# A change to a kernel

A Trainium2 kernel in raw Bass. Each change is traced through the code before it is run; then its result is given, and at the end why.

## The inputs

From the reference program:

~~~python
kernel_name = 'mk_xattn_ffn_d2_seqx_r8_7f0c51'
~~~

The reference program's inputs, by name, type and shape:

~~~text
x: float32 [32, 128, 128]
ctx_1024: float32 [32, 77, 128]
mask_1x1xSxS2_ik0: int32 [1, 1, 128, 77]
L0_xattn_wq: float32 [1024, 128]
L0_xattn_wk: float32 [256, 128]
L0_xattn_wv: float32 [256, 128]
L0_xattn_wo: float32 [128, 1024]
L0_xattn_q_norm_w: float32 [64]
L0_xattn_k_norm_w: float32 [64]
L0_ffn_wg: float32 [8, 128]
L0_ffn_w1: float32 [8, 256, 128]
L0_ffn_w3: float32 [8, 256, 128]
L0_ffn_w2: float32 [8, 128, 256]
L1_xattn_w_q: float32 [128, 128]
L1_xattn_w_k: float32 [128, 128]
L1_xattn_w_v: float32 [128, 128]
L1_xattn_w_o: float32 [128, 128]
L1_ffn_wqkv: float32 [2, 128, 1536]
L1_ffn_q_scale: float32 [2, 64]
L1_ffn_k_scale: float32 [2, 64]
L1_ffn_wo: float32 [2, 512, 128]
L1_ffn_ln_g: float32 [2, 128]
L1_ffn_ln_b: float32 [2, 128]
L1_ffn_w1: float32 [2, 128, 682]
L1_ffn_b1: float32 [2, 682]
L1_ffn_w2: float32 [2, 341, 128]
L1_ffn_b2: float32 [2, 128]
~~~

## The kernel

This version passes the check below. Parts that the changes do not touch are left out, as marked.

~~~python
from contextlib import ExitStack
import numpy as np
import concourse.bass as bass
from concourse import mybir
F32 = mybir.dt.float32
F32R = mybir.dt.float32r
BF16 = mybir.dt.bfloat16
I32 = mybir.dt.int32
U32 = mybir.dt.uint32
ALU = mybir.AluOpType
ACT = mybir.ActivationFunctionType
AX = mybir.AxisListType
NB = 32
T = 128
D = 128
SK = 77
H0, HK0, DH0 = 16, 4, 64
NE, INTER = 8, 256
# ... lines 19 to 24 left out
GB = 4
# ... lines 26 to 31 left out
SEG = 2
NBS = NB // SEG
TB = NBS * T // 128
ROOM = NBS * T + 128
NT = TB * 2 + NE
YROWS = NT * 128
ZROWS = (NE * ROOM + 128 + 2047) // 2048 * 2048
class It:
    def __init__(self, i, phase, n, unroll, part):
        self.i, self.phase, self.n, self.unroll, self.part = i, phase, n, unroll, part
        self.static = type(i) is int
    def b(self, lag):
        if self.static and not 0 <= self.i - lag < self.n:
            return None
        return self.i - lag
    def m(self, lag, size):
        return (self.phase - lag) % size
    def seen(self, lag):
        return not self.static or self.i >= lag
    def upto(self, lag, base=0):
        last = min(self.i - lag, self.n - 1) if self.static else self.i - lag
        return last + base + 1
def pipeline(eng, n, lags, unroll, body, parts=None, between=None):
    assert lags % unroll == 0 and (n - lags) % unroll == 0
    ends = (parts or []) + [n]
    for i in range(lags):
        body(It(i, i % unroll, n, unroll, 0))
    for part, end in enumerate(ends):
        first = lags if part == 0 else ends[part - 1]
        assert (end - first) % unroll == 0
        if part > 0 and between is not None:
            between(part - 1)
        with eng.Fori(first, end - unroll + 1, unroll) as r:
            for u in range(unroll):
                body(It(r + u, u, n, unroll, part))
    for i in range(n, n + lags):
        body(It(i, i % unroll, n, unroll, len(ends) - 1))
    if between is not None:
        between(len(ends) - 1)
def past(b):
    return type(b) is not int or b >= 0
# ... lines 73 to 76 left out
def program(nc, out, x_in, ctx_in, mask_in, wq0_in, wkv0_in, wo0_in, nrm0_in, wg_in, w1e_in, w3e_in, w2e_in,
            l1_in, wqkv_in, qks_in, wol_in, lng_in, w1l_in, b1l_in, w2l_in,
            ident_in, band_in, rot_in, keyi_in, head_in):
    with ExitStack() as ctx:
# ... lines 81 to 84 left out
        def at(name, shape, dt=F32):
            size = 2 if dt == BF16 else 4
            for n in shape[1:]:
                size *= n
            t = nc.alloc_sbuf_tensor_at(name, shape, dt, offset=room[0])
            room[0] += (size + 31) // 32 * 32
            assert room[0] <= nc.sbuf_usable_end, name
            return t
        R = [ctx.enter_context(nc.psum_tensor(f"slot{i}", [128, 2, 512], F32)) for i in range(4)]
        def bank(k):
            return R[k // 2][:, k % 2, :]
        X = at("X", [128, NB, D])
# ... lines 97 to 100 left out
        ident = at("ident", [128, 128])
# ... lines 102 to 109 left out
        keyi = at("keyi", [128, GB, NE])
# ... lines 111 to 114 left out
        expert = at("expert", [128, NE])
        region = at("region", [128, NE])
        steps = at("steps", [128, NBS])
# ... lines 118 to 124 stand in the diff
        r_["id"] = at("r_id", [128, NB, 2])
        r_["oh"] = at("r_oh", [128, 4, 2, NE])
        r_["M"] = at("r_M", [128, 4, NE], BF16)
        r_["Ms"] = at("r_Ms", [128, SEG, NE], BF16)
        r_["red"] = at("r_red", [128, NE])
# ... lines 130 to 136 stand in the diff
        r_["dn"] = at("r_dn", [128, NB])
        h_ = {}
        h_["gt"] = at("h_gt", [128, NE, NBS])
# ... lines 140 to 142 left out
        h_["ge"] = at("h_ge", [128, NT, NE])
        h_["et"] = at("h_et", [128, NT])
        h_["gn"] = at("h_gn", [128, NT, NE])
        h_["st"] = at("h_st", [128, NT])
        h_["of"] = at("h_of", [128, NT])
        h_["ba"] = at("h_ba", [128, NT])
        table = {}
        h_["dx"] = at("h_dx", [128, SEG, NE])
        h_["eq"] = at("h_eq", [128, 2 * NBS, NE])
        h_["sh"] = at("h_sh", [128, 2 * NBS])
        for n in ("expert", "read"):
            table[n] = at("t_" + n, [128, SEG * NT], I32)
# ... lines 155 to 163 left out
        stage = at("stage", [128, 2, 2048])
# ... lines 165 to 219 left out
        c_ = {}
# ... lines 221 to 227 left out
        c_["kl"] = at("c_kl", [128, SK])
        c_["kb"] = [at(f"c_kb{p}", [128, 2, 4, SK], F32R) for p in "hl"]
        c_["vz"] = at("c_vz", [128, 4, 4, 4 * 40])
        c_["nm"] = at("c_nm", [128, 16])
        c_["p"] = at("c_p", [128, 2, 16, SK])
        c_["rcT"] = at("c_rcT", [128, 128])
        c_["pT"] = at("c_pT", [128, 16, 128])
        c_["oT"] = at("c_oT", [128, 2, 128])
# ... lines 236 to 257 left out
        f["xn"] = at("f_xn", [128, GB, 128])
# ... lines 259 to 263 left out
        xs = [nc.dram_tensor(f"routed{h}", (ZROWS, D), F32, kind="Internal").ap() for h in range(SEG)]
        ys = nc.dram_tensor("answers", (SEG * YROWS, D), F32, kind="Internal").ap()
        made = {}
        def S(name):
            if name not in made:
                made[name] = sem(name)
            return made[name]
        def load(e):
            def laid(dst, src, done):
                names = "abcd"[:len(dst.shape) - 1]
                e.dma_start(dst[:].rearrange(f"p {' '.join(names)} -> p ({' '.join(names)})"), src).then_inc(S(done), 16)
            half = NB // 2 * D
            e.dma_start(stage[:, 0, 0:1024], wq0_in).then_inc(S("stage0_in"), 16)
            e.dma_start(stage[:, 1, 0:512], wkv0_in).then_inc(S("stage1_in"), 16)
            e.dma_start(X[:, 0:NB // 2, :], x_in[:, 0:half].rearrange("p (b d) -> p b d", d=D)).then_inc(S("x0_in"), 16)
            for dst, src in ((ident, ident_in), (band, band_in), (mask, mask_in), (nrm0, nrm0_in), (wg, wg_in)):
                laid(dst, src, "const_in")
            laid(ctx_sb, ctx_in, "ctx_in")
            e.dma_start(X[:, NB // 2:NB, :], x_in[:, half:2 * half].rearrange("p (b d) -> p b d", d=D)).then_inc(S("x1_in"), 16)
            for dst, src in ((wo0, wo0_in), (head, head_in), (keyi, keyi_in), (l1, l1_in), (wol, wol_in), (w2l, w2l_in),
                             (lng, lng_in), (b1l, b1l_in), (rot, rot_in), (qks, qks_in), (w2e, w2e_in)):
# ... lines 285 to 295 stand in the diff
        def split_act(e):
            for n, (dst, w) in enumerate(((wq0[0][:], 1024), (wkv0[0][:], 512))):
                e.wait_ge(S(f"stage{n}_in"), 16)
                e.activation(dst, stage[:, n, 0:w], ACT.Copy).then_inc(S("high"), 1)
            e.wait_ge(S("const_in"), 16 * N_CONST)
            e.activation(identb[:], ident[:], ACT.Copy).then_inc(S("high"), 1)
# ... lines 302 to 305 left out
        def staged_experts(n):
            return stage[:, n, :].rearrange("p (a b) -> p a b", b=INTER)
        def split_expert_act(e, n):
            e.wait_ge(S(f"stage{n}_in"), 32)
            e.activation(half_of_experts(w13[0], n), staged_experts(n), ACT.Copy).then_inc(S("high"), 1)
        def split_expert_dve(e, n):
            e.wait_ge(S("high"), 7 + n + 1)
            e.tensor_tensor(half_of_experts(w13[1], n), staged_experts(n), half_of_experts(w13[0], n).bitcast(F32),
                            ALU.subtract).then_inc(S("split"), 1)
        def split_dve(e):
# ... lines 316 to 322 left out
            for n, ((hi, lo), w) in enumerate(((wq0, 1024), (wkv0, 512))):
                e.wait_ge(S("high"), n + 1)
                e.tensor_tensor(lo[:], stage[:, n, 0:w], hi[:].bitcast(F32), ALU.subtract).then_inc(S("split"), 1)
# ... lines 326 to 334 left out
        def first_stats(e, n):
            b = n * ST
            e.wait_ge(S(f"x{2 * b // NB}_in"), 16)
            for u in range(ST):
                e.bn_stats(st[:, u, :], X[:, b + u, :]).then_inc(S("stat0"), 1)
# ... lines 340 to 367 left out
        A_PART = 24
        def a_tensor(e):
            e.wait_ge(S("split"), 2)
            e.wait_ge(S("const"), 4)
            e.wait_ge(S("counted"), 9)
            def logits(b):
                e.wait_ge(S("r_v"), count(b, 2, 4))
                e.matmul(R[1][:, 1, 128:128 + NE], r_["xT"][:], wg[:], start=True, stop=True).then_inc(S("r_p"), 1)
            def body(it):
                b = it.b(2)
                if b is not None:
                    if it.seen(4):
                        e.wait_ge(S("ac_oTe"), it.upto(4))
                    if it.static:
# ... lines 382 to 384 left out
                    for c in range(8):
                        mm = e.transpose(R[1][:, c // 4, 128 * (c % 4):128 * (c % 4) + 128],
                                         a["q"][:, 128 * c:128 * c + 128], ident[:])
                    mm.then_inc(S("a_qT"), 1)
                b = it.b(1)
                if b is not None:
# ... lines 391 to 393 left out
                    if it.static:
# ... lines 395 to 406 left out
                if b is not None:
                    for half, slot in ((0, 2), (1, 3)):
# ... lines 409 to 415 left out
                        for c in range(8):
                            h = 8 * half + 4 * (c // 4) + 2 * (c % 2) + c // 2 % 2
                            mm = e.transpose(R[slot][0:SK, c // 4, 128 * (c % 4):128 * (c % 4) + 128], a["p"][:, h, :], ident[:])
# ... lines 419 to 426 left out
                b5 = it.b(5)
                if b5 is not None:
                    if it.seen(2):
                        e.wait_ge(S("a_qTe"), it.upto(2))
# ... lines 431 to 437 stand in the diff
                    e.wait_ge(S("a_kTe"), count(b))
                    for half, slot in ((0, 2), (1, 3)):
# ... lines 440 to 445 left out
                        if half == 1 and b5 is not None:
                            logits(b5)
# ... lines 448 to 452 left out
                if b5 is not None:
                    if b is None:
                        logits(b5)
                    if it.m(5, 4) == 3:
                        e.wait_ge(S("r_M"), count(b5))
                        e.wait_ge(S("r_Ms"), count(b5))
                        e.wait_ge(S("r_v"), count(b5, 4, 4))
                        e.matmul(R[1][:, 1, 160:192], upper[:], r_["M"][:].rearrange("p a b -> p (a b)"), start=True, stop=False)
                        for j in range(GB):
                            for k in range(j):
                                e.matmul(R[1][:, 1, 160 + NE * j:168 + NE * j], onesb[:], r_["M"][:, k, :], start=False, stop=False)
                            mm = e.matmul(R[1][:, 1, 160 + NE * j:168 + NE * j], onesb[:], r_["Ms"][:, it.part, :],
                                          start=False, stop=(j == GB - 1))
                        mm.then_inc(S("r_pf"), 4)
                b = it.b(3)
                if b is not None:
                    if b5 is not None:
                        e.wait_ge(S("r_v"), count(b5, 4, 4))
                        if it.m(5, 4) == 3:
                            e.wait_ge(S("r_ps"), count(b5))
                    if it.seen(1):
                        e.wait_ge(S("ac_v"), it.upto(1))
                    if it.static:
# ... lines 476 to 492 left out
                if b is not None:
                    e.wait_ge(S("ac_xn"), count(b))
                    e.transpose(R[0][:, 1, 384:512], a["xn"][:, it.m(0, 2), :], ident[:]).then_inc(S("ac_xTp"), 1)
                b = it.b(1)
                if b is not None:
                    e.wait_ge(S("a_k"), count(b, 3, 3))
                    for c in range(4):
                        mm = e.transpose(R[0][:, 1, SK * c:SK * c + SK],
                                         a["kn"][0:SK, c, :, :].rearrange("p a b -> p (a b)"), ident[0:SK, 0:SK])
                    mm.then_inc(S("a_pj"), 1)
                b = it.b(4)
                if b is not None:
                    if it.seen(1):
                        e.wait_ge(S("a_ev"), nth(it.upto(1), 3, 3))
                    if it.static:
# ... lines 508 to 513 left out
                if it.static and it.i == 3:
                    e.wait_ge(S("late_in"), 16 * N_LATE)
            def totals(h):
                e.wait_ge(S("ac_oTe"), (A_PART - 3 if h == 0 else NB))
# ... lines 518 to 524 stand in the diff
                if b is not None:
                    e.wait_ge(S("a_qT"), count(b))
                    e.activation(a["qT"][:].rearrange("p (a c) t -> p a (c t)", a=2), R[1][:], ACT.Copy).then_inc(S("a_qTe"), 1)
                b = it.b(1)
                if b is not None:
                    e.wait_ge(S("a_pj"), count(b, 1, 3))
                    if past(b - 1):
# ... lines 532 to 539 left out
                if b is not None:
                    e.wait_ge(S("a_pj"), count(b, 2, 3))
                    if past(b - 1):
# ... lines 543 to 545 left out
                    if past(b - 1):
# ... lines 547 to 561 left out
                if it.static and 2 <= it.i <= 3:
                    split_expert_act(e, it.i - 2)
            pipeline(e, NB, 8, 4, body, [A_PART])
# ... lines 565 to 575 left out
        def layernorm(e, src, dst, b, m):
            return e.tensor_scalar(dst[:, m:m + 1, :], rows(src, b), mv[:, bass.ds(b, 1), 0:1].rearrange("p a b -> p (a b)"),
                                   rs[:, bass.ds(b, 1)], ALU.subtract, ALU.mult)
        def a_vector(e):
            e.wait_ge(S("rs"), 1)
            def largest(b, it, half, slot):
                s = R[slot][:, :, 0:4 * SK].rearrange("p a (j k) -> p a j k", k=SK)
                h = slice(8 * half, 8 * half + 8)
                e.wait_ge(S(("ac_Sa", "ac_Sb")[half]), count(b))
                e.tensor_reduce(a["mx"][:, h], s, AX.X, ALU.max, negate=True).then_inc(S(("ac_mxa", "ac_mxb")[half]), 1)
                e.wait_ge(S("a_rq"), count(b))
                e.wait_ge(S(("ac_mxa", "ac_mxb")[half]), count(b))
                e.tensor_tensor(a["nm"][:, h], a["mx"][:, h], a["rq"][:, it.m(2, 2), h], ALU.mult)\
                    .then_inc(S(("a_nma", "a_nmb")[half]), 1)
            def step(b, n):
                return (b - 3) * 8 + 4 * n
            def chosen(b):
                e.wait_ge(S("r_v"), count(b, 4, 4))
                e.tensor_copy(r_["id"][:, bass.ds(b - 3, GB), :], r_["ix"][:, :, 0:2]).then_inc(S("r_g"), 4)
                e.tensor_tensor(r_["dl"][:, bass.ds(b - 3, GB)], r_["mx"][:, :, 1], r_["mx"][:, :, 0], ALU.subtract)\
                    .then_inc(S("r_dl"), 4)
                e.wait_ge(S("r_g"), step(b, 1))
                e.tensor_tensor(r_["oh"][:].rearrange("p a b k -> p (a b) k"),
                                r_["id"][:, bass.ds(b - 3, GB), :].rearrange("p a b -> p (a b)").unsqueeze(2).to_broadcast([128, 2 * GB, NE]),
# ... lines 600 to 606 stand in the diff
                e.tensor_reduce(r_["red"][:], r_["M"][:].rearrange("p a b -> p b a"), AX.X, ALU.add).then_inc(S("r_g"), 4)
                e.wait_ge(S("r_ps"), count(b))
                for k in range(2):
                    i = e.tensor_tensor(r_["t"][:, :, k, :], r_["oh"][:, :, k, :], r_["pf"][:], ALU.mult)
                i.then_inc(S("r_g"), 4)
                e.wait_ge(S("r_g"), step(b, 3))
                e.tensor_tensor(r_["Ms"][:, h, :], r_["Ms"][:, h, :], r_["red"][:], ALU.add).then_inc(S("r_Ms"), 4)
# ... lines 614 to 620 stand in the diff
                e.wait_ge(S("r_n"), h + 1)
                e.tensor_tensor(w["gt"][:], R[1][:, 1, 192:192 + NE].unsqueeze(2).to_broadcast([128, NE, NBS]),
                                steps[:].unsqueeze(1).to_broadcast([128, NE, NBS]), ALU.is_gt).then_inc(S("r_nr"), 1)
                e.wait_ge(S("r_nr"), h + 1)
                e.tensor_reduce(w["nt"][:], w["gt"][:], AX.X, ALU.add).then_inc(S("h_"), 1)
# ... lines 626 to 628 left out
                e.tensor_reduce(w["cu"][:], w["cm"][:], AX.X, ALU.add).then_inc(S("h_"), 1)
                e.wait_ge(S("h_"), 9 * h + 3)
                e.tensor_tensor(w["ge"][:], tile[:].unsqueeze(2).to_broadcast([128, NT, NE]),
                                w["cu"][:].unsqueeze(1).to_broadcast([128, NT, NE]), ALU.is_ge).then_inc(S("h_"), 1)
                e.wait_ge(S("h_"), 9 * h + 4)
                e.tensor_reduce(w["et"][:], w["ge"][:], AX.X, ALU.add).then_inc(S("h_"), 1)
                e.tensor_tensor(w["gn"][:], w["ge"][:], w["nt"][:].unsqueeze(1).to_broadcast([128, NT, NE]), ALU.mult).then_inc(S("h_"), 1)
                e.wait_ge(S("h_"), 9 * h + 6)
                e.tensor_reduce(w["st"][:], w["gn"][:], AX.X, ALU.add).then_inc(S("h_"), 1)
                e.tensor_scalar(table["expert"][:, n], w["et"][:], float(NE - 1), None, ALU.min).then_inc(S("r_tab"), 1)
# ... lines 639 to 646 left out
                e.tensor_scalar(table["read"][:, n], w["ba"][:], float(NE * ROOM), None, ALU.min).then_inc(S("r_tab"), 1)
# ... lines 648 to 651 left out
            def answers(h):
                w = h_
                b = slice(NBS * h, NBS * h + NBS)
                flat2 = lambda t: t[:, b, :].rearrange("p a b -> p (a b)")
                e.wait_ge(S("h_dx"), 2 * h + 2)
                e.tensor_tensor(w["eq"][:], flat2(r_["id"]).unsqueeze(2).to_broadcast([128, 2 * NBS, NE]),
                                expert[:].unsqueeze(1).to_broadcast([128, 2 * NBS, NE]), ALU.is_equal).then_inc(S("r_w"), 1)
                e.wait_ge(S("r_w"), 4 * h + 1)
                e.tensor_tensor(w["eq"][:], w["eq"][:], w["dx"][:, h, :].unsqueeze(1).to_broadcast([128, 2 * NBS, NE]), ALU.mult)\
                    .then_inc(S("r_w"), 1)
                e.wait_ge(S("r_w"), 4 * h + 2)
                e.tensor_reduce(w["sh"][:], w["eq"][:], AX.X, ALU.add).then_inc(S("r_w"), 1)
                e.wait_ge(S("r_w"), 4 * h + 3)
                e.scalar_tensor_tensor(out=flat2(r_["pos"]), in0=w["sh"][:], scalar=float(h * YROWS), in1=flat2(r_["pr"]),
                                       op0=ALU.add, op1=ALU.add).then_inc(S("r_w"), 1)
            def sums(b, half):
                h = slice(8 * half, 8 * half + 8)
                e.wait_ge(S(("ac_expa", "ac_expb")[half]), count(b))
                e.tensor_reduce(a["sum"][:, h], a["p"][:, h, :], AX.X, ALU.add).then_inc(S("a_sum"), 1)
                e.wait_ge(S("a_sum"), count(b, 1 + 2 * half, 4))
                e.reciprocal(a["rc"][:, h], a["sum"][:, h]).then_inc(S("a_sum"), 1)
            def body(it):
                b = it.b(0)
                if b is not None:
                    layernorm(e, X, a["xn"], b, it.m(0, 2)).then_inc(S("ac_xn"), 1)
                b5 = it.b(5)
# ... lines 678 to 687 stand in the diff
                    e.tensor_copy(a["pT"][0:SK, 8:16, :].rearrange("p (a c) t -> p a (c t)", a=2), R[3][0:SK, :, :])\
                        .then_inc(S("ac_pTb"), 1)
                if b5 is not None:
                    e.wait_ge(S("r_p"), count(b5, 1, 2))
                    e.tensor_copy(r_["xT"][:], R[1][:, 1, 0:128]).then_inc(S("r_v"), 1)
                b = it.b(2)
                if b is not None:
                    largest(b, it, 0, 2)
                if b5 is not None:
                    e.wait_ge(S("r_p"), count(b5, 2, 2))
                    apart(e)
                    e.max(r_["mx"][:, m, :], R[1][:, 1, 128:128 + NE]).then_inc(S("r_v"), 1)
                    e.wait_ge(S("r_v"), count(b5, 3, 4))
                    apart(e)
# ... lines 702 to 708 stand in the diff
                    e.tensor_reduce(a["ssk"][0:SK, :], a["sqk"][0:SK, :].rearrange("p (h d) -> p h d", d=DH0),
                                    AX.X, ALU.add).then_inc(S("a_var"), 1)
# ... lines 711 to 714 left out
                    e.tensor_reduce(a["ssq"][:], a["sq"][:].rearrange("p (h d) -> p h d", d=DH0), AX.X, ALU.add)\
                        .then_inc(S("a_var"), 1)
                b = it.b(2)
                if b is not None:
                    largest(b, it, 1, 3)
                b = it.b(1)
                if b is not None:
                    e.wait_ge(S("a_var"), count(b, 3, 4))
                    if past(b - 1):
# ... lines 724 to 747 left out
                if b4 is not None:
                    e.wait_ge(S("ac_wo"), count(b4))
                    e.tensor_tensor(rows(X, b4), rows(X, b4), R[0][:, 0:1, 0:128], ALU.add).then_inc(S("ac_add"), 1)
# ... lines 751 to 755 left out
                if b4 is not None:
                    e.wait_ge(S("ac_add"), count(b4))
                    apart(e)
                    e.bn_stats(st[:, 0, :], rows(X, b4)).then_inc(S("ac_bn"), 1)
                    stats_tail(e, b4, S("ac_bn"), S("ac_ag"), S("ac_ve"))
                if it.static and it.i < NB // ST:
                    if it.i >= 2:
                        split_expert_dve(e, it.i - 2)
                    if it.i < NB // ST - 1:
# ... lines 765 to 771 stand in the diff
            e.tensor_scalar(r_["w"][:, 0, :], r_["dn"][:], 1.0, None, ALU.add).then_inc(S("r_w"), 1)
            e.wait_ge(S("r_w"), 9)
# ... lines 774 to 782 left out
        def root(e, b):
            apart(e)
            return e.tensor_tensor(rs[:, bass.ds(b, 1)], mv[:, bass.ds(b, 1), 1:2].rearrange("p a b -> p (a b)"),
                                   nhalf[:, 0:1], ALU.pow)
        def scatter(e, it, j, lag):
            b = it.b(lag)
            if b is not None:
# ... lines 790 to 803 stand in the diff
                    split_context(e, a, it, b)
                b = it.b(1)
                if b is not None:
                    e.wait_ge(S("a_ev"), count(b, 2, 3))
                    if past(b - 1):
# ... lines 809 to 813 left out
                    if past(b - 1):
# ... lines 815 to 824 left out
                if b is not None:
                    e.wait_ge(S("a_var"), count(b, 4, 4))
                    if past(b - 2):
# ... lines 828 to 833 left out
                if it.static and it.i < NB // ST - 1:
                    first_roots(e, it.i + 1)
# ... lines 836 to 842 stand in the diff
                e.wait_ge(S("a_pj"), count(it.i - 4, 2, 3))
            e.tensor_copy(t["c"][0][:, m:m + 1, :], rows(ctx_sb, b)).then_inc(S("ac_ch"), 1)
# ... lines 845 to 848 left out
        LAST = SEG * NT - 1
        def b_tensor(e):
            e.wait_ge(S("ac_add"), count(NB - 1))
            e.wait_ge(S("ac_xl"), count(NB - 1))
            e.wait_ge(S("a_kTe"), count(NB - 1))
# ... lines 854 to 859 stand in the diff
                    m = it.m(0, 4)
                    if past(b - 2):
                        e.wait_ge(S("b_xl"), count(b - 2))
                    e.wait_ge(S(f"b_x{m}"), 4 * (b - m) + 16)
                    e.transpose(bank(m % 2)[:, 0:128], t["x"][:, m, :], ident[:]).then_inc(S("b_T1"), 1)
# ... lines 865 to 871 stand in the diff
                    passes(e, bank(2 + q), [x[:, q, :] for x in t["xT"]],
                           [w[:, bass.ds(k, 1), :].rearrange("p a b -> p (a b)") for w in w13]).then_inc(S("b_H"), 1)
                b = it.b(2)
                if b is not None:
                    q = it.m(2, 2)
                    if past(b - 2):
                        e.wait_ge(S("b_gT"), count(b - 2))
                    e.wait_ge(S("b_g"), count(b))
                    for c in range(2):
                        mm = e.transpose(bank(4 + q)[:, 128 * c:128 * c + 128], t["g"][:, q, 128 * c:128 * c + 128], ident[:])
                    mm.then_inc(S("b_T2"), 1)
# ... lines 883 to 889 stand in the diff
                    for c in range(2):
# ... lines 891 to 897 stand in the diff
                b = it.b(0)
                if b is not None:
                    q = it.m(0, 2)
                    e.wait_ge(S("b_T1"), count(b))
                    if past(b - 2):
# ... lines 903 to 910 left out
                if b is not None:
                    q = it.m(2, 2)
                    if past(b - 2):
# ... lines 914 to 916 left out
            pipeline(e, SEG * NT, 4, 4, body)
        def b_vector(e):
            t = g_
            def body(it):
# ... lines 921 to 927 left out
                if b is not None:
                    q = it.m(1, 2)
                    if past(b - 2):
# ... lines 931 to 934 left out
                if b is not None:
                    m = it.m(3, 4)
                    e.wait_ge(S("b_Y"), count(b))
                    if past(b - 4):
                        e.wait_ge(S(f"b_out{m}"), 4 * (b - m))
                    e.tensor_copy(t["y"][:, m, :], bank(6 + m % 2)[:, 0:128]).then_inc(S("b_ye"), 1)
            pipeline(e, SEG * NT, 4, 4, body)
        def b_sync(e):
            t = g_
            def body(it):
                b = it.b(0)
                if b is not None:
                    m = it.m(0, 4)
                    k = e.value_load(table["read"][0:1, bass.ds(b, 1)], min_val=0, max_val=NE * ROOM)
                    if past(b - 4):
                        e.wait_ge(S("b_T1"), count(b - 4))
                    e.dma_start(t["x"][:, m, :], xs[it.part][bass.ds(k, 128), :]).then_inc(S(f"b_x{m}"), 16)
                b = it.b(8)
                if b is not None:
                    m = it.m(8, 4)
                    e.wait_ge(S("b_ye"), count(b))
                    e.dma_start(ys[bass.ds(b * 128, 128), :], t["y"][:, m, :]).then_inc(S(f"b_out{m}"), 16)
            def routed(h):
                if h < SEG:
                    e.wait_ge(S("r_tab"), 3 * h + 3)
                    for j in range(GB):
                        e.wait_ge(S(f"r_sc{j}"), 32 * (NBS // GB) * (h + 1))
            def between(part):
                if part + 1 < SEG:
                    routed(part + 1)
            routed(0)
            pipeline(e, SEG * NT, 8, 4, body, [NT], between)
        d_weights = ((0, slice(0, 1536), wqkv[0], 48), (1, slice(0, 1536), wqkv[1], 48),
                     (0, slice(0, 2 * HID), w1l[0], 64), (0, slice(2 * HID, 4 * HID), w1l[1], 64))
        def split_layers_act(e, n):
            half, cols, (hi, _), value = d_weights[n]
            e.wait_ge(S(f"stage{half}_in"), value)
            e.activation(hi[:], stage[:, half, cols], ACT.Copy).then_inc(S("high"), 1)
        def split_layers_dve(e, n):
            half, cols, (hi, lo), _ = d_weights[n]
            e.wait_ge(S("high"), 9 + n + 1)
            e.tensor_tensor(lo[:], stage[:, half, cols], hi[:].bitcast(F32), ALU.subtract).then_inc(S("split"), 1)
        def c_tensor(e):
            t = c_
# ... lines 979 to 981 left out
            def body(it):
                for half, slot in ((0, 2), (1, 3)):
                    b = it.b(5)
                    if b is not None:
# ... lines 986 to 992 left out
                        for k in range(8):
                            mm = e.transpose(R[1][0:SK, k // 4, 128 * (k % 4):128 * (k % 4) + 128],
                                             t["p"][:, it.m(5, 2), 8 * half + k, :], ident[:])
                        mm.then_inc(S(("ac_PTa", "ac_PTb")[half]), 1)
                    b = it.b(4)
                    if b is not None:
# ... lines 999 to 1009 left out
                        for n, (w, x) in enumerate(((1, 0), (0, 1), (0, 0))):
# ... lines 1011 to 1048 left out
                if b is not None:
                    e.wait_ge(S("ac_xn"), count(b, base=NB))
                    e.transpose(R[0][:, 1, 128:256], t["xn"][:, it.m(2, 2), :], ident[:]).then_inc(S("ac_xTp"), 1)
# ... lines 1052 to 1056 left out
            pipeline(e, NB, 8, 4, body)
        def c_scalar(e):
            t = c_
# ... lines 1060 to 1062 left out
            def body(it):
# ... lines 1064 to 1086 left out
                if it.static and 0 <= it.i <= 3:
                    split_layers_act(e, it.i)
            pipeline(e, NB, 8, 4, body)
        def c_vector(e):
            t = c_
# ... lines 1092 to 1094 left out
            def largest(b, half, slot):
                s = R[slot][:, :, 0:4 * SK].rearrange("p a (j k) -> p a j k", k=SK)
                e.wait_ge(S(("ac_Sa", "ac_Sb")[half]), count(b, base=NB))
                e.tensor_reduce(t["nm"][:, 8 * half:8 * half + 8], s, AX.X, ALU.max, negate=True)\
                    .then_inc(S(("ac_mxa", "ac_mxb")[half]), 1)
            def body(it):
                b = it.b(2)
# ... lines 1102 to 1107 stand in the diff
                    e.wait_ge(S(f"c_g{m}"), 8 * (b - m) + 32)
                    for k in range(2):
                        if k == 1:
                            e.wait_ge(S("c_mix"), count(b, 1, 2))
                        e.scalar_tensor_tensor(out=rows(X, b), in0=t["yg"][:, m, k:k + 1, :], scalar=r_["w"][:, k, bass.ds(b, 1)],
                                               in1=rows(X, b), op0=ALU.mult, op1=ALU.add).then_inc(S("c_mix"), 1)
                    e.wait_ge(S("c_mix"), count(b, 2, 2))
                    apart(e)
                    e.bn_stats(st[:, 1, :], rows(X, b)).then_inc(S("c_st"), 1)
                    e.wait_ge(S("c_st"), count(b, 1, 3))
                    apart(e)
# ... lines 1119 to 1128 stand in the diff
                    e.scalar_tensor_tensor(out=t["qT"][1][:, it.m(3, 2), :], in0=R[0][:, 0, 0:128], scalar=float(DH1) ** -0.5,
                                           in1=t["qT"][0][:, it.m(3, 2), :].bitcast(F32), op0=ALU.mult, op1=ALU.subtract)\
# ... lines 1131 to 1154 left out
                if b4 is not None:
                    e.tensor_tensor(rows(X, b4), rows(X, b4), R[0][:, 1:2, 256:384], ALU.add).then_inc(S("ac_add"), 1)
                if b4 is not None:
                    e.wait_ge(S("ac_add"), count(b4, base=NB))
                    apart(e)
                    e.bn_stats(st[:, 0, :], rows(X, b4)).then_inc(S("ac_bn"), 1)
                    stats_tail(e, b4, S("ac_bn"), S("ac_ag"), S("ac_ve"), base=NB)
                if it.static and 0 <= it.i <= 3:
                    split_layers_dve(e, it.i)
                if it.static and it.i in (1, 2):
# ... lines 1165 to 1167 left out
            pipeline(e, NB, 8, 4, body)
        def c_pool(e):
            e.wait_ge(S("r_w"), 8)
            for m in range(4):
                e.wait_ge(S(f"b_out{m}"), 16 * SEG * NT // 4)
            def body(it):
                b = it.b(0)
                if b is not None:
                    m = it.m(0, 4)
                    if past(b - 4):
                        e.wait_ge(S("c_mix"), count(b - 4, 2, 2))
                    apart(e)
                    e.tensor_copy(c_["gi"][:, m, :], r_["pos"][:, bass.ds(b, 1), :].rearrange("p a b -> p (a b)")).then_inc(S("c_gi"), 1)
                    e.wait_ge(S("c_gi"), count(b))
                    apart(e)
                    for k in range(2):
                        e.indirect_dma_start(c_["yg"][:, m, k, :], None, ys[:, :],
                                             bass.IndirectOffsetOnAxis(ap=c_["gi"][:, m, k:k + 1], axis=0)).then_inc(S(f"c_g{m}"), 16)
                b = it.b(1)
                if b is not None:
                    e.wait_ge(S("c_st"), count(b, 3, 3))
                    root(e, b).then_inc(S("c_rs"), 1)
                b = it.b(2)
                if b is not None:
                    m = it.m(2, 4)
                    if past(it.i - 6):
                        e.wait_ge(S("c_proj"), count(it.i - 6))
                    apart(e)
                    e.tensor_copy(c_["c"][:, m:m + 1, :], rows(ctx_sb, b)).then_inc(S("ac_ch"), 1)
# ... lines 1197 to 1200 left out
            pipeline(e, NB, 8, 4, body)
        def load_d(e):
            e.wait_ge(S("b_Y"), LAST + 1)
            e.dma_start(stage[:, 0, 0:1536], wqkv_in[:, 0:1536]).then_inc(S("stage0_in"), 16)
            e.dma_start(stage[:, 1, 0:1536], wqkv_in[:, 1536:3072]).then_inc(S("stage1_in"), 16)
            e.wait_ge(S("split"), 5)
            e.dma_start(stage[:, 0, 0:4 * HID], w1l_in).then_inc(S("stage0_in"), 16)
# ... lines 1208 to 1219 left out
        def da_tensor(e, l):
            t, B = d, NB * l
            da_start(e, l)
            e.wait_ge(S("split"), 8)
            e.wait_ge(S("d_con"), 7)
            def body(it):
                b = it.b(2)
                if b is not None:
                    x = [x[:, it.m(2, 2), :] for x in t["hT"]]
                    if past(b - 1):
                        e.wait_ge(S("d_rot"), count(b - 1, 3, 3, base=B))
                    if past(b - 1):
# ... lines 1232 to 1287 left out
                if b is not None:
                    e.wait_ge(S(f"d_z_{it.m(1, 4)}"), 8 * (b + B) + 32 - 8 * it.m(1, 4))
                    e.transpose(R[1][:, 0, 128:256], t["z"][:, it.m(1, 4), :], ident[:]).then_inc(S("d_zT"), 1)
# ... lines 1291 to 1344 left out
        def da_vector(e, l):
            t, B = d, NB * l
            da_start(e, l)
            def body(it):
# ... lines 1349 to 1355 left out
                    e.tensor_tensor(t["on"][:, it.m(5, 2), :].rearrange("p (a j k) -> p a j k", a=2, j=4), o[:, :, :, 0:64],
                                    rc.unsqueeze(3).to_broadcast([128, 2, 4, 64]), ALU.mult).then_inc(S("d_div"), 1)
                b = it.b(0)
                if b is not None and l == 0:
                    e.tensor_scalar(rows(Z, b), rows(X, b), mv[:, bass.ds(b, 1), 0:1].rearrange("p a b -> p (a b)"),
                                    rs[:, bass.ds(b, 1)], ALU.subtract, ALU.mult).then_inc(S("d_zn"), 1)
# ... lines 1362 to 1403 left out
                b5 = it.b(5)
                if b5 is not None:
                    e.wait_ge(S("d_wo"), count(b5, base=B))
                    e.tensor_tensor(rows(Z, b5), rows(Z, b5), R[1][:, 0:1, 0:128], ALU.add).then_inc(S("d_add"), 1)
# ... lines 1408 to 1432 left out
        def da_sync(e, l):
# ... lines 1434 to 1438 left out
            def body(it):
                b = it.b(0)
                if b is not None:
# ... lines 1442 to 1448 left out
                    e.dma_start(d["z"][:, m:m + 1, 0:64], Z[:, bass.ds(b, 1), 0:64]).then_inc(S(f"d_z_{m}"), 16)
                    e.dma_start(d["z"][1:128, m:m + 1, 64:128], Z[0:127, bass.ds(b, 1), 64:128]).then_inc(S(f"d_z_{m}"), 16)
                b = it.b(5)
                if b is not None:
                    s = S(f"d_h2_{it.m(5, 4)}")
                    e.wait_ge(S("d_add"), count(b, base=B))
                    e.dma_start(H2[:, bass.ds(b, 1), 0:64], Z[:, bass.ds(b, 1), 0:64]).then_inc(s, 16)
                    e.dma_start(H2[1:128, bass.ds(b, 1), 64:128], Z[0:127, bass.ds(b, 1), 64:128]).then_inc(s, 16)
# ... lines 1457 to 1533 left out
                            i = e.tensor_scalar(t["xn"][:, j:j + 1, :], rows(H2, bj),
                                                mv[:, bass.ds(bj, 1), 0:1].rearrange("p a b -> p (a b)"), rs[:, bass.ds(bj, 1)],
                                                ALU.subtract, ALU.mult)
# ... lines 1537 to 1562 left out
        def df_sync(e):
            def body(it):
                b = it.b(2)
                if b is not None:
                    m = it.m(2, 2)
                    e.wait_ge(S("f_o"), count(b))
                    e.dma_start(out[:, bass.ds(b * 512, 512)], f["o"][:, m, :]).then_inc(S(f"out{m}"), 16)
# ... lines 1570 to 1664 left out
def kernel(**inputs):
# ... lines 1666 to 1670 left out
    for name, value in laid.items():
        value = np.ascontiguousarray(value)
        arrays["in_" + name] = value
        args[name + "_in"] = nc.dram_tensor("in_" + name, value.shape, mybir.dt.from_np(value.dtype), kind="ExternalInput").ap()
# ... lines 1675 to 1678 left out
~~~

## The check

Each version is built for the chip and then run in the instruction-level simulator with its race detector on. The run must end, and the outputs must be finite and agree with the reference within bounds. A version can fail by a data race, a semaphore race, a deadlock, NaN or inf, wrong values, a read of memory that it has not written, or a refusal by the build. The simulator fills memory that was never written with NaN and refuses most reads of bytes that still belong to an earlier tile.

## Change 1, to the kernel above

~~~diff
--- before.py
+++ after.py
@@ -118,7 +118,7 @@
         order = at("order", [128, NE, NE])
         tile = at("tile", [128, NT])
         r_ = {}
-        r_["xn"] = at("r_xn", [128, 4, 128])
+        r_["xn"] = at("r_xn", [128, 2 * GB, 128])
         r_["xT"] = at("r_xT", [128, 128])
         r_["mx"] = at("r_mx", [128, 4, 8])
         r_["ix"] = at("r_ix", [128, 4, 8], U32)
@@ -130,7 +130,7 @@
         r_["pf"] = at("r_pf", [128, 4, NE])
         r_["t"] = at("r_t", [128, 4, 2, NE])
         r_["pr"] = at("r_pr", [128, NB, 2])
-        r_["ps"] = at("r_ps", [128, 4, 2], U32)
+        r_["ps"] = at("r_ps", [128, 2, GB, 2], U32)
         r_["pos"] = at("r_pos", [128, NB, 2], U32)
         r_["dl"] = at("r_dl", [128, NB])
         r_["w"] = at("r_w", [128, 2, NB])
@@ -285,11 +285,10 @@
                 laid(dst, src, "late_in")
             e.wait_ge(S("zeros"), 1)
             nothing = zero[:].unsqueeze(1).to_broadcast([128, ZROWS // 512, 512])
+            for n, src in enumerate((w1e_in, w3e_in)):
+                e.wait_ge(S("split"), n + 1)
+                e.dma_start(stage[:, n, :], src).then_inc(S(f"stage{n}_in"), 16)
             for h in range(SEG):
-                if h == 1:
-                    for n, src in enumerate((w1e_in, w3e_in)):
-                        e.wait_ge(S("split"), n + 1)
-                        e.dma_start(stage[:, n, :], src).then_inc(S(f"stage{n}_in"), 16)
                 e.dma_start(xs[h].rearrange("(p r) d -> p (r d)", p=128).rearrange("p (r d) -> p r d", d=512), nothing)\
                     .then_inc(S(f"cleared{h}"), 16)
         N_CONST, N_LATE = 5, 11
@@ -431,7 +430,7 @@
                     if it.static and it.seen(4):
                         e.wait_ge(S("ac_oTe"), it.upto(4))
                     e.wait_ge(S("r_v"), count(b5, 1, 4))
-                    e.transpose(R[1][:, 1, 0:128], r_["xn"][:, it.m(5, 4), :], ident[:]).then_inc(S("r_p"), 1)
+                    e.transpose(R[1][:, 1, 0:128], r_["xn"][:, it.m(5, 8), :], ident[:]).then_inc(S("r_p"), 1)
                 b = it.b(2)
                 if b is not None:
                     e.wait_ge(S("a_qTe"), count(b))
@@ -518,7 +517,7 @@
                 e.wait_ge(S("r_Ms"), 4 + NBS * (h + 1))
                 e.matmul(R[1][:, 1, 192:192 + NE], onesb[:], r_["Ms"][:, h, :], start=True, stop=True).then_inc(S("r_n"), 1)
                 e.wait_ge(S("r_nr"), h + 1)
-            pipeline(e, NB, 8, 4, body, [A_PART], totals)
+            pipeline(e, NB, 8, 8, body, [A_PART], totals)
         def a_scalar(e):
             def body(it):
                 b = it.b(2)
@@ -600,7 +599,7 @@
                                 expert[:].unsqueeze(1).to_broadcast([128, 2 * GB, NE]), ALU.is_equal).then_inc(S("r_g"), 4)
                 e.wait_ge(S("r_g"), step(b, 2))
                 e.tensor_tensor(r_["M"][:], r_["oh"][:, :, 0, :], r_["oh"][:, :, 1, :], ALU.add).then_inc(S("r_M"), 4)
-            def places(b, h):
+            def places(b, h, p):
                 e.wait_ge(S("r_pf"), count(b))
                 e.tensor_tensor(r_["pf"][:], R[1][:, 1, 160:192].rearrange("p (a b) -> p a b", b=NE),
                                 region[:].unsqueeze(1).to_broadcast([128, GB, NE]), ALU.add).then_inc(S("r_ps"), 4)
@@ -614,7 +613,7 @@
                 e.wait_ge(S("r_g"), step(b, 4))
                 e.tensor_reduce(r_["pr"][:, bass.ds(b - 3, GB), :], r_["t"][:], AX.X, ALU.add).then_inc(S("r_g"), 16)
                 e.wait_ge(S("r_g"), step(b, 8))
-                e.tensor_copy(r_["ps"][:], r_["pr"][:, bass.ds(b - 3, GB), :]).then_inc(S("r_at"), 4)
+                e.tensor_copy(r_["ps"][:, p, :, :], r_["pr"][:, bass.ds(b - 3, GB), :]).then_inc(S("r_at"), 4)
             def tables(h):
                 w = h_
                 n = slice(NT * h, NT * h + NT)
@@ -678,10 +677,10 @@
                 if b5 is not None:
                     m = it.m(5, 4)
                     e.wait_ge(S("ac_rs"), count(b5))
-                    if past(b5 - 4):
-                        e.wait_ge(S(f"r_sc{m}"), 8 * (b5 - m))
+                    if past(b5 - 8):
+                        e.wait_ge(S(f"r_sc{m}"), 8 * (b5 - m) - 32)
                     apart(e)
-                    layernorm(e, X, r_["xn"], b5, m).then_inc(S("r_v"), 1)
+                    layernorm(e, X, r_["xn"], b5, it.m(5, 8)).then_inc(S("r_v"), 1)
                 b = it.b(3)
                 if b is not None:
                     e.wait_ge(S("ac_PTb"), count(b))
@@ -702,7 +701,7 @@
                     e.max_index(r_["ix"][:, m, :], r_["mx"][:, m, :], R[1][:, 1, 128:128 + NE]).then_inc(S("r_v"), 1)
                     if m == 3:
                         chosen(b5)
-                        places(b5, it.part)
+                        places(b5, it.part, it.m(8, 8) // GB)
                 b = it.b(1)
                 if b is not None:
                     e.wait_ge(S("a_k"), count(b, 1, 3))
@@ -765,7 +764,7 @@
                         first_stats(e, it.i + 1)
                     else:
                         e.wait_ge(S("rs"), NB // ST)
-            pipeline(e, NB, 8, 4, body, [A_PART], tables)
+            pipeline(e, NB, 16, 8, body, [A_PART], tables)
             for h in range(SEG):
                 answers(h)
             e.wait_ge(S("r_ex"), 1)
@@ -790,14 +789,16 @@
                 e.wait_ge(S("r_at"), b + (GB - j))
                 apart(e)
                 for k in range(2):
-                    e.indirect_dma_start(xs[it.part][:, :], bass.IndirectOffsetOnAxis(ap=r_["ps"][:, j, k:k + 1], axis=0),
-                                         r_["xn"][:, j, :], None).then_inc(S(f"r_sc{j}"), 16)
+                    e.indirect_dma_start(xs[it.part][:, :], bass.IndirectOffsetOnAxis(ap=r_["ps"][:, it.m(lag, 8) // GB, j, k:k + 1], axis=0),
+                                         r_["xn"][:, it.m(lag, 8), :], None).then_inc(S(f"r_sc{j}"), 16)
         def a_pool(e):
             e.wait_ge(S("ctx_in"), 16)
             def body(it):
-                if it.phase > 0:
-                    scatter(e, it, it.phase - 1, 9)
-                if it.phase == 3:
+                if it.static and it.i == 7:
+                    e.wait_ge(S("cleared0"), 16)
+                if it.phase % 4 > 0:
+                    scatter(e, it, it.phase % 4 - 1, 9)
+                if it.phase % 4 == 3:
                     scatter(e, it, 3, 8)
                 b = it.b(0)
                 if b is not None:
@@ -836,7 +837,7 @@
             def cleared(h):
                 if h == 0:
                     e.wait_ge(S("cleared1"), 16)
-            pipeline(e, NB, 8, 4, body, [A_PART], cleared)
+            pipeline(e, NB, 8, 8, body, [A_PART], cleared)
         def split_context(e, t, it, b):
             m = it.m(0, 4)
             if past(it.i - 4):
@@ -854,6 +855,7 @@
             e.wait_ge(S("ac_expb"), count(NB - 1))
             e.wait_ge(S("split"), 4)
             t = g_
+            expert_of = [e.alloc_register(f"expert_of{j}") for j in range(8)]
             def body(it):
                 b = it.b(0)
                 if b is not None:
@@ -865,7 +867,9 @@
                 b = it.b(1)
                 if b is not None:
                     q = it.m(1, 2)
-                    k = e.value_load(table["expert"][0:1, bass.ds(b, 1)], min_val=0, max_val=NE - 1)
+                    if it.m(1, 4) == 0:
+                        e.load(expert_of[it.m(1, 8):it.m(1, 8) + 4], table["expert"][0:1, bass.ds(b, 4)])
+                    k = e.snap(expert_of[it.m(1, 8)], min_val=0, max_val=NE - 1)
                     if past(b - 2):
                         e.wait_ge(S("b_g"), count(b - 2))
                     e.wait_ge(S("b_xl"), count(b))
@@ -883,7 +887,7 @@
                 b = it.b(3)
                 if b is not None:
                     q = it.m(3, 2)
-                    k = e.value_load(table["expert"][0:1, bass.ds(b, 1)], min_val=0, max_val=NE - 1)
+                    k = e.snap(expert_of[it.m(3, 8)], min_val=0, max_val=NE - 1)
                     if past(b - 2):
                         e.wait_ge(S("b_ye"), count(b - 2))
                     e.wait_ge(S("b_gT"), count(b))
@@ -891,7 +895,7 @@
                         mm = e.matmul(bank(6 + q)[:, 0:128], t["gT"][:, q, c, :], w2e[:, bass.ds(2 * k + c, 1), :].rearrange("p a b -> p (a b)"),
                                       start=(c == 0), stop=(c == 1))
                     mm.then_inc(S("b_Y"), 1)
-            pipeline(e, SEG * NT, 4, 4, body)
+            pipeline(e, SEG * NT, 8, 8, body)
         def b_scalar(e):
             t = g_
             def body(it):
@@ -1102,6 +1106,10 @@
                 if b is not None:
                     e.wait_ge(S("c_rs"), count(b))
                     layernorm(e, X, t["xn"], b, it.m(2, 2)).then_inc(S("ac_xn"), 1)
+                b = it.b(4)
+                if b is not None:
+                    largest(b, 0, 2)
+                    largest(b, 1, 3)
                 b = it.b(1)
                 if b is not None:
                     m = it.m(1, 4)
@@ -1119,10 +1127,6 @@
                     e.bn_aggr(agg[:, 1, :], st[:, 1, :]).then_inc(S("c_st"), 1)
                     e.wait_ge(S("c_st"), count(b, 2, 3))
                     e.tensor_tensor(rows(mv, b), agg[:, 1:2, :], eps[:, 1:2, :], ALU.add).then_inc(S("c_st"), 1)
-                b = it.b(4)
-                if b is not None:
-                    largest(b, 0, 2)
-                    largest(b, 1, 3)
                 b = it.b(3)
                 if b is not None:
                     e.wait_ge(S("ac_v"), count(b, base=NB))
~~~

### Trace

1. Hunks in order.
   - `r_["xn"]` grows from 4 to 8 slots, and `r_["ps"]` to two sets of four.
   - The load queue issues the expert weights into `stage` ahead of both clearings of `xs`.
   - `a_tensor` reads `r_["xn"]` at `it.m(5, 8)` and unrolls by 8.
   - `places` takes a set `p` and writes `r_["ps"][:, p]`.
   - `a_vector` guards its `r_["xn"]` write with `past(b5 - 8)` and `r_sc{m}` at `8 * (b5 - m) - 32`, and runs 16 static trips with unroll 8.
   - `scatter` indexes `ps` and `xn` by `it.m(lag, 8)`. `a_pool` waits for `cleared0` at trip 7 and unrolls by 8.
   - `b_tensor` loads four expert numbers into registers at once, snaps them, and unrolls by 8.
   - `c_vector` moves `largest` for lag 4 ahead of the lag 1 mix.

2. Space: `xn` grows by 4*128*4 = 2048 bytes a partition and `ps` by 32 bytes. The total cannot be formed from the printed lines, and the growth is small.

3. Load order. Do the weights, placed first, starve `cleared0`? They wait on `split` 1 and 2. Those come from `split_dve`, after `high` 1 and 2 and the first `stage` loads, none of which needs a clearing. `stage[:, n]` is overwritten only after its subtraction, which itself follows the activation. `split_expert_act` waits for 32, the total of both loads of that half. Pool's wait at `it.i == 7` stands before the first scatter (i=9), and both clearings still lie ahead of their users: `cleared(0)` waits for `cleared1` before part 1. This closes.

4. Pipeline arithmetic.
   - Tensor and Pool in phase A: 8 static trips, then r=8, 16, the between call, r=24, and a tail of 32..39.
   - Vector: 16 static trips, then r=16, the between call, r=24, and a tail of 32..47.
   - The asserts hold: (32-16)%8=0, (24-16)%8=0, (32-24)%8=0. `between(0)` stays at trip 24 on each.
   - The extra tail trips give None for lags up to 8.
   - Every `first` is a multiple of 8, so `it.m(x, 8)` equals the block number modulo 8.

5. Do slots agree between writer and readers? Block 0: Vector at i=5 writes `xn` slot 0, and Tensor at i=5 reads slot 0. `places` for b5=3 runs at i=8 with `it.m(8, 8)//4` = 0. Pool at i=9, lag 9, j=0 uses ps set 0 and xn slot 0. At i=11, lag 8, j=3, the slot is 3 and the set 0. Group 1: b5=7 at i=12 gives p=1; Pool at i=13 has b=4, slot 4, set 1. Last group: b5=31 at i=36 gives p=1, and Pool at i=39 has b=31, slot 7, set 1. Part 0 ends with b=15 at i=23, and b=16 comes at i=25 in part 1. The indices are right.

6. Count on reuse. Each block raises `r_sc{m}` by 32 through two indirect DMAs. Let g be the group of b5 = 4g+m. The slot was last read by group g-2, and the wait is 8*4g-32 = 32(g-1), the total of groups 0..g-2. For g=2, m=0 (b5=8, i=13), the wait is 32. As a number it is the right total for the slot being reused.

7. Can increments of group g-1 meet that wait in place of group g-2's? Take g=2, m=0.
   - Block 4's scatter on Pool needs only `r_at` >= 8.
   - That comes from `places` for b5=7 at Vector trip 12, ahead of Vector's wait at trip 13.
   - Vector's earlier trips for b5=0..7 have `past(b5 - 8)` false, so nothing has waited for block 0's scatter.
   - Pool's `scatter` waits on `r_at` and on no `r_sc`; its other printed waits (`a_ev`, `a_var`) concern compute.
   - So block 0's two DMAs and block 4's two DMAs can all be in flight on `r_sc0`, and 32 may be filled by a mixture of the four.

8. Does sharing the GpSimd queue order them? The Trainium skill's page "DMA: Bandwidth & Descriptors" states that each of the 16 engines posts its own +1, that engines finish independently, and that two DMAs in flight on one semaphore let the wait pass before the first has landed. It asks for one semaphore per in-flight slot. Here eight slots share four semaphores. The queue therefore does not close it.

9. What did the version before have? Its wait was 8*(b5-m) = 32g, every increment issued so far on `r_sc{m}`; group g's scatter could not be issued until Vector passed that wait and ran `places`. Only one set of increments could meet it. The new value 32g-32 is a partial count with a later group possibly pending. A middle trip, b5=16 (g=4), waits for 96 while block 12's scatter may already be issued beside block 8's: the same shape.

10. The consequence reaches the slot itself: `layernorm` at b5=8 writes `xn` slot 0 while block 0's scatter may still read it, and `places` rewrites `ps` set 0 under the same cover. It also reaches `b_sync`: `routed(0)` waits for `r_sc{j}` >= 128 (four groups), while group 4's scatter can now be issued with only groups 0..2 known complete. Before, group 4 followed the full 128.

11. `b_tensor`: 80 tiles, (80-8)%8=0. At i=1 registers 0..3 take b=0..3; at i=5 registers 4..7. At i=9 registers 0..3 are reloaded for b=8..11, while lag 3 is at b=6, register 6; register 3's last use was i=6. The last load, b=76, covers 76..79. Groups of four do not straddle tile 40. The wait for `r_tab` lies in lines left out. Each use goes through `snap`, so no stale value is read. The slice form of `load` is not shown elsewhere; nothing printed speaks against it.

12. `c_vector`: `largest` for b=i-4 now precedes the mix of b=i-1. The scores of block i-4 use `qT`, produced at lag 3 one trip earlier, and no printed line makes them depend on the lag 1 mix. No cycle is visible, though part of `c_tensor` is left out.

13. Weighing: indices, counts and registers trace cleanly, and no printed line gives a deadlock or refusal. The fault is the partial wait on `r_sc{m}`, first met at b5=8, which increments of two unordered scatters can satisfy. It is a property of the orderings, so a detector can report it even if the timing is kind. The overwrite of `xn` that follows from it is a data race, but it depends on the ambiguous wait, which should be named first. The forecast is a semaphore race; the remaining doubt is whether the detector treats DMAs of one GpSimd queue as ordered.

Verdict before the run: it fails with a semaphore race (chance of passing: 27 in 100).

### Result

The version failed with a semaphore race.

~~~text
SemaphoreRace: DVE (I-3966) waits for semaphore $112 r_sc0 >= 32, which can be met by Pool (I-8359) (incremented it to 16), Pool (I-8362) (incremented it to 32) and also by Pool (I-8611) (incremented it to 48), Pool (I-8614) (incremented it to 64): on hardware the wait may pass after either.
~~~

## Trying a fix

Step 7 found this fault. DVE's `r_sc0 >= 32` is the guard at `b5` = 8: Pool I-8359 and I-8362 are likely block 0's two DMAs, I-8611 and I-8614 block 4's. Step 10 adds `routed`. Adjacent slots of one set must share each of the four semaphores.

~~~diff
--- before.py
+++ after.py
@@ -679,5 +679,5 @@
                     e.wait_ge(S("ac_rs"), count(b5))
                     if past(b5 - 8):
-                        e.wait_ge(S(f"r_sc{m}"), 8 * (b5 - m) - 32)
+                        e.wait_ge(S(f"r_sc{it.m(5, 8) // 2}"), 8 * (b5 - it.m(5, 8)))
                     apart(e)
                     layernorm(e, X, r_["xn"], b5, it.m(5, 8)).then_inc(S("r_v"), 1)
@@ -791,5 +791,5 @@
                 for k in range(2):
                     e.indirect_dma_start(xs[it.part][:, :], bass.IndirectOffsetOnAxis(ap=r_["ps"][:, it.m(lag, 8) // GB, j, k:k + 1], axis=0),
-                                         r_["xn"][:, it.m(lag, 8), :], None).then_inc(S(f"r_sc{j}"), 16)
+                                         r_["xn"][:, it.m(lag, 8), :], None).then_inc(S(f"r_sc{it.m(lag, 8) // 2}"), 16)
         def a_pool(e):
             e.wait_ge(S("ctx_in"), 16)
~~~

Two slots of one group raise `r_sc` by 64, so `b5` = 8 waits for 64 and `b5` = 16 for 128, each the whole count; the next scatters on it follow that wait through `places`. `routed` keeps 128 and 256, and no semaphore is added. Waiting for a pair brings no cycle: Pool scatters block 3 at trip 11, Vector first waits at 13. A second fault hidden in the register loads or the moved `largest` remains possible. Chance of passing: 87 in 100.

The patched version passed the check.

The run confirms that waits for 64, 128 and, from `b5` = 24 on, 192 on four semaphores suffice in the simulator; it was not run on a chip. That waiting for a pair brings no cycle rested partly on lines left out of `a_pool` and `a_vector`; the run met no deadlock. The patch cures the fault and keeps eight slots. It adds an order at each even `b5` from 8 on: at `b5` = 8, for one, Vector also waits for block 1's scatter. The "must" in "Adjacent slots of one set must share" is too strong: non-adjacent slots of one set could share too. No run tested the register loads or the moved `largest` alone.

## Why change 1 failed

A wait for a count is sound if each increment it does not count is ordered after the wait or after those it counts. Before the change, the next scatters on the semaphore followed the wait through `places`. After it, block 4's increments of `r_sc0` are ordered neither after Vector's wait for 32 nor after block 0's increments. The skill's DMA page supports the rule: two DMAs on one semaphore can fill a count early.

By that page a chip could be harmed too: `layernorm` could overwrite rows that a scatter still reads (not run).

The trace in hindsight. The forecast was right. Step 7 decided it, with step 8 refusing the queue as an order.

Two statements are false. The first is in step 7: "its other printed waits (`a_ev`, `a_var`) concern compute". Pool's printed waits also include `ctx_in`, `cleared0`, `cleared1` and `a_pj`, two of them for the clearing DMAs. None waits for a scatter, so the finding stands. The second is in step 11: "The wait for `r_tab` lies in lines left out". `b_tensor` is printed whole and has no such wait. The wait is the printed one in `routed` of `b_sync`, and `b_tensor` follows it through `b_x{m}`: the DMA that raises it is issued after `routed`, and Tensor waits for that of tile b one trip before it loads the four expert numbers from b on.

The result settles step 13's doubt for this wait: the checker does not take the increments of `r_sc0` by these indirect DMAs of one Pool queue as ordered. Step 10's second fault, `routed(0)` at 128, was not reported. The patched version removes it with that value unchanged, since group 4's scatters follow Vector's waits for 128 on `r_sc0` and `r_sc1`, and group 5's on `r_sc2` and `r_sc3`. Step 12 rested partly on left-out lines and step 11 on an unshown form of `load`; the patched version keeps both changes and passes.

To carry over. When a buffer fed to DMAs gets more slots and the reuse wait is lowered by one round, check whether a later round's DMA can already raise the same semaphore; if it can, and its increments are not ordered after those that the wait counts, give the two rounds separate semaphores or keep an order between them. Slots of one round may share a semaphore if the wait is for their whole count.
